# A change to a kernel

A Trainium2 kernel in raw Bass. Each change is traced through the code before it is run; then its result is given, and at the end why.

## The inputs

From the reference program:

~~~python
kernel_name = 'mk_flamingo_gated_d2_seqx_r4_0a4cf0'
~~~

The reference program's inputs, by name, type and shape:

~~~text
x: float32 [2, 1024, 256]
ctx_1024: float32 [2, 77, 256]
mask_BxS2_bf0: bool [2, 77]
g_xattn: float32 [2]
g_ffn: float32 [2]
L0_xattn_Wq: float32 [256, 256]
L0_xattn_bq: float32 [256]
L0_xattn_Wk: float32 [256, 256]
L0_xattn_bk: float32 [256]
L0_xattn_Wv: float32 [256, 256]
L0_xattn_bv: float32 [256]
L0_ffn_w_gate: float32 [768, 256]
L0_ffn_w_up: float32 [768, 256]
L0_ffn_w_down: float32 [256, 768]
L1_xattn_Wq: float32 [256, 256]
L1_xattn_bq: float32 [256]
L1_xattn_Wk: float32 [256, 256]
L1_xattn_bk: float32 [256]
L1_xattn_Wv: float32 [256, 256]
L1_xattn_bv: float32 [256]
L1_xattn_Wo: float32 [256, 256]
L1_xattn_bo: float32 [256]
L1_xattn_logit_scale: float32 [16]
L1_xattn_bias_table: float32 [257, 16]
L1_ffn_w_red: float32 [256, 16]
L1_ffn_wg: float32 [8, 16]
L1_ffn_W1: float32 [8, 256, 512]
L1_ffn_b1: float32 [8, 512]
L1_ffn_W2: float32 [8, 512, 256]
L1_ffn_b2: float32 [8, 256]
~~~

## The kernel

This version passes the check below. Parts that the changes do not touch are left out, as marked.

~~~python
import numpy as np
import concourse.bass as bass
from concourse import mybir
from contextlib import ExitStack
F32 = mybir.dt.float32
BF16 = mybir.dt.bfloat16
I16 = mybir.dt.int16
I32 = mybir.dt.int32
U8 = mybir.dt.uint8
ALU = mybir.AluOpType
ACT = mybir.ActivationFunctionType
AX = mybir.AxisListType
ds = bass.ds
P = 128
NB, S, D = 2, 1024, 256
NT = NB * S // P
TB = S // P
KEYS = 77
CH = D // P
H, HD = 16, 16
# ... lines 21 to 25 left out
F = 768
FJ = F // P
BLK = 32
QB = 512
NQB = NB * S // QB
# ... lines 31 to 38 left out
ROW = D + 2
NMR, RSTD = D, D + 1
# ... lines 41 to 52 left out
class Signals:
    def __init__(self, sem):
        self.ld_l0 = sem("ld_l0")
        self.ld_x = sem("ld_x")
        self.ld_x1 = sem("ld_x1")
        self.ld_ffn = sem("ld_ffn")
# ... lines 59 to 71 left out
        self.wq0T_ps = sem("wq0T_ps")
        self.wq0T_sb = sem("wq0T_sb")
        self.k0_ps = sem("k0_ps")
        self.k0_sb = sem("k0_sb")
        self.a0_ps = sem("a0_ps")
        self.a0_sb = sem("a0_sb")
        self.v0_ps = sem("v0_ps")
        self.v0_sb = sem("v0_sb")
# ... lines 80 to 93 left out
        self.tg_sb = sem("tg_sb")
        self.wo_sb = sem("wo_sb")
        self.wstep_sb = sem("wstep_sb")
        self.wsteps_sb = sem("wsteps_sb")
        self.wround_sb = sem("wround_sb")
        self.wq_sb = sem("wq_sb")
        self.wT_ps = sem("wT_ps")
        self.wT_sb = sem("wT_sb")
        self.mv_a = sem("mv_a")
        self.rstd_a = sem("rstd_a")
        self.keep_sb = sem("keep_sb")
# ... lines 105 to 113 stand in the diff
        self.pT0_ps = sem("pT0_ps")
        self.pT0_sb = sem("pT0_sb")
        self.o0_ps = sem("o0_ps")
        self.x1_done = sem("x1_done")
        self.mv_b = sem("mv_b")
        self.rstd_b = sem("rstd_b")
        self.y_b = sem("y_b")
        self.y2T_ps = sem("y2T_ps")
        self.y2T_sb = sem("y2T_sb")
        self.am_sb = sem("am_sb")
        self.ar_sb = sem("ar_sb")
# ... lines 125 to 127 left out
        self.gu_ps = sem("gu_ps")
        self.gu_sb = sem("gu_sb")
# ... lines 130 to 198 left out
        self.dve_step = sem("dve_step")
# ... lines 200 to 203 left out
class Chain:
    def __init__(self, eng, sem):
        self.eng, self.sem, self.base, self.n = eng, sem, 0, 0
    def mark(self, ins):
        self.n += 1
        ins.then_inc(self.sem, 1)
        return self.base + self.n
    def link(self, ins):
        self.eng.wait_ge(self.sem, self.mark(ins))
    def enter(self, i, per):
        self.done, self.per = self.base + self.n, per
        self.base, self.n = self.done + i * per, 0
    def leave(self, times):
        assert self.n == self.per, (self.n, self.per)
        self.base, self.n = self.done + times * self.per, 0
def flamingo_kernel(nc, a, out):
    ctx = ExitStack()
    with ctx:
        def sb(name, shape, dt=F32):
            return ctx.enter_context(nc.sbuf_tensor(name, shape, dt))
        def sem(name):
            return ctx.enter_context(nc.semaphore(name))
        bank = [ctx.enter_context(nc.psum_tensor(f"bank{i}", [P, 512], F32)) for i in range(8)]
        pb = [b[:, :] for b in bank]
        rows_d = nc.dram_tensor("token_rows", [NT * P, ROW], F32).ap()
        ext_d = nc.dram_tensor("bias_by_distance", [H, EXT], F32).ap()
        X = sb("x_rows", [P, NT, ROW])
        YT = sb("yT", [P, CH, NB * S])
        BIGG = sb("big_g", [P, FJ * NB * S])
        BIGU = sb("big_u", [P, FJ * NB * S])
        TMP = sb("tmp", [P, 6144])
        FW = sb("ffn_w", [P, 4608])
        GT = BIGG[:, :].rearrange("p (j n) -> p j n", j=FJ)
        UT_ = BIGU[:, :].rearrange("p (j n) -> p j n", j=FJ)
        def part(reg, off, shape, dt=F32):
            n = int(np.prod(shape[1:]))
            words = n if dt in (F32, I32) else n // 2
            v = reg[0:shape[0], off:off + words]
            if dt != F32:
                v = v.bitcast(dt)
            if len(shape) == 3:
                v = v.rearrange("p (a b) -> p a b", a=shape[1])
            if len(shape) == 4:
                v = v.rearrange("p (a b c) -> p a b c", a=shape[1], b=shape[2])
            return v
        ident = sb("ident", [P, P])
        flipb = sb("flipb", [P, P], BF16)
        ones = sb("ones", [P, P])
        onesb = sb("onesb", [P, P], BF16)
        before = sb("before", [P, P], BF16)
        headof = sb("headof", [P, 8])
        expand = part(BIGU, 10880, [H, D])
# ... lines 256 to 258 left out
        lane_i = part(BIGG, 4608, [P, P], I32)
        lane = sb("lane", [P, P], BF16)
        turn_i = part(BIGG, 4864, [P, NT], I32)
        self_i = part(BIGG, 4896, [P, NT], I32)
# ... lines 263 to 265 left out
        slot_i = part(BIGG, 4928, [P, NS, E - 1], I32)
        slot = sb("slot", [P, NS, E - 1])
        nth = sb("nth", [P, NS])
        rank_i = part(BIGG, 5120, [P, E], I32)
        rank = sb("rank", [P, E])
        gates = sb("gates", [P, 4])
        tg = sb("tg", [P, 4])
        CTX = part(BIGU, 8192, [KEYS, NB, D])
        WK0 = part(BIGU, 0, [P, CH, D])
        WQ0 = part(BIGU, 512, [P, CH, D])
        WV0 = part(BIGU, 1024, [P, CH, D])
        bq0 = sb("bq0", [P, CH])
        bk0 = sb("bk0", [P, CH])
        bv0 = part(BIGU, 8704, [1, D])
        CTXT = part(BIGU, 8960, [P, CH, NB * KEYS])
# ... lines 281 to 294 stand in the diff
        nmax = sb("nmax", [P, 4])
        den = sb("den", [P, 4])
        rden = sb("rden", [P, 4])
        WN = part(TMP, 0, [P, 18 * 8, BLK])
# ... lines 299 to 309 stand in the diff
        amP = sb("amP", [P, 2 * NQB])
        sc = sb("scalars", [P, 32])
        HF = 3 * QB
        ng = part(TMP, 0, [P, 2, HF], I16)
        sig = part(TMP, 2 * HF, [P, 2, HF])
        nz = part(TMP, 0, [P, 2, HF], I16)
        nu = part(TMP, HF, [P, 2, HF], I16)
        y3 = part(TMP, 0, [P, 4, D])
        WK1 = part(BIGU, 9280, [P, CH, D])
        WV1 = part(BIGU, 9792, [P, CH, D])
# ... lines 320 to 323 left out
        bv1 = part(BIGU, 10304, [1, D])
# ... lines 325 to 330 left out
        keep = part(BIGU, 10560, [P, NB * KEYS])
# ... lines 332 to 335 left out
        mrow = part(BIGU, 10720, [1, NB * KEYS])
# ... lines 337 to 393 left out
        mv4 = sb("mv4", [P, NT, 2])
        ve4 = sb("ve4", [P, NT])
        rstd4 = sb("rstd4", [P, NT])
# ... lines 397 to 415 left out
        def _(sp):
# ... lines 417 to 427 left out
            sp.dma_start(bq0[:, :], column(a["L0_xattn_bq"]), allow_slow_non_contiguous=True).then_inc(s.ld_l0, 16)
            sp.dma_start(bv0, row(a["L0_xattn_bv"])).then_inc(s.ld_l0, 16)
            for n, g in enumerate(("g_xattn", "g_ffn")):
                sp.dma_start(gates[:, 2 * n:2 * n + 2], row(a[g]).to_broadcast([P, 2])).then_inc(s.ld_l0, 16)
            for b in range(NB):
                sp.dma_start(X[:, b * TB:(b + 1) * TB, 0:D],
                             a["x"][b].rearrange("(t p) d -> p t d", p=P)).then_inc((s.ld_x, s.ld_x1)[b], 16)
            for n, w in enumerate(("L0_ffn_w_gate", "L0_ffn_w_up")):
                sp.dma_start(WN[:, n * 48:(n + 1) * 48, :].rearrange("p (j q) k -> p j (q k)", j=FJ),
                             a[w].rearrange("(j p) c -> p j c", p=P)).then_inc(s.ld_ffn, 16)
            sp.dma_start(WN[:, 96:144, :].rearrange("p (j q) k -> p j (q k)", j=CH),
                         a["L0_ffn_w_down"].rearrange("(j p) c -> p j c", p=P)).then_inc(s.ld_ffn, 16)
# ... lines 440 to 446 left out
            sp.dma_start(bo1[:, :], row(a["L1_xattn_bo"]).to_broadcast([P, D])).then_inc(s.ld_l1, 16)
            sp.dma_start(ls[:, :], a["L1_xattn_logit_scale"].rearrange("(h a) -> h a", a=1)).then_inc(s.ld_l1, 16)
            mask = a["mask_BxS2_bf0"].rearrange("b k -> (b k)").rearrange("(a n) -> a n", a=1)
            sp.dma_start(keep8[:, :], mask.to_broadcast([P, NB * KEYS])).then_inc(s.ld_l1, 16)
# ... lines 451 to 463 left out
            sp.wait_ge(s.p_done, 2 + 2 * NQB)
# ... lines 465 to 475 left out
            sp.dma_start(B1, row(a["L1_ffn_b1"].rearrange("e h -> (e h)")).to_broadcast([P, E * HID])).then_inc(s.ld_b1, 16)
            sp.wait_ge(s.x3_done, NT)
            sp.dma_start(B2, row(a["L1_ffn_b2"].rearrange("e h -> (e h)")).to_broadcast([P, E * D])).then_inc(s.ld_b2, 16)
            rows_t = rows_d.rearrange("(t p) c -> p t c", p=P)
            sp.wait_ge(s.ln_row, 1)
            sp.dma_start(rows_t[:, 0:TB, :], X[:, 0:TB, :]).then_inc(s.row_stored0, 16)
            sp.dma_start(rows_t[:, TB + NEAR:NT, :], X[:, TB + NEAR:NT, :]).then_inc(s.row_stored1, 16)
            sp.wait_ge(s.ln_row, 2)
            sp.dma_start(rows_t[:, TB:TB + NEAR, :], X[:, TB:TB + NEAR, :]).then_inc(s.row_stored2, 16)
        @block.gpsimd
        def _(pool):
# ... lines 487 to 489 left out
            c.link(pool.affine_select(out=ident[:, :], in_=ident[:, :], compare_op=ALU.not_equal, fill=1.0,
                                      base=0, pattern=[[-1, P]], channel_multiplier=1))
            pool.tensor_copy(onesb[:, :], ones[:, :])
            c.link(pool.memset(flipb[:, :], 0.0))
            c.link(pool.affine_select(out=flipb[:, :], in_=flipb[:, :], compare_op=ALU.not_equal, fill=1.0,
                                      base=-(P - 1), pattern=[[1, P]], channel_multiplier=1))
# ... lines 496 to 499 left out
            c.link(pool.affine_select(out=headof[:, :], in_=ones[:, 0:8], compare_op=ALU.is_ge, fill=0.0,
                                      base=0, pattern=[[-HD, 8]], channel_multiplier=1))
            c.link(pool.affine_select(out=headof[:, :], in_=headof[:, :], compare_op=ALU.is_ge, fill=0.0,
                                      base=HD - 1, pattern=[[HD, 8]], channel_multiplier=-1))
            c.link(pool.memset(expand, 1.0))
            c.link(pool.affine_select(out=expand, in_=expand, compare_op=ALU.is_ge, fill=0.0,
                                      base=0, pattern=[[1, D]], channel_multiplier=-HD))
            c.link(pool.affine_select(out=expand, in_=expand, compare_op=ALU.is_ge, fill=0.0,
                                      base=HD - 1, pattern=[[-1, D]], channel_multiplier=HD))
            c.link(pool.affine_select(out=before[:, :], in_=onesb[:, :], compare_op=ALU.is_gt, fill=0.0,
                                      base=0, pattern=[[1, P]], channel_multiplier=-1))
# ... lines 511 to 514 left out
            c.link(pool.iota(turn_i, pattern=[[1, NT]], base=1, channel_multiplier=0))
            c.link(pool.iota(self_i, pattern=[[0, NT]], base=0, channel_multiplier=1))
            c.link(pool.iota(slot_i, pattern=[[1, NS], [0, E - 1]], base=0, channel_multiplier=0))
            c.link(pool.iota(rank_i, pattern=[[-1, E]], base=E, channel_multiplier=0))
# ... lines 519 to 524 left out
            def rstds(t, mv_ready, done, per):
                pool.wait_ge(mv_ready, t + 4)
                pool.sem_inc(s.pool_past, 1)
                c.link(pool.tensor_scalar(ve[:, :], mv[:, :, 1], EPS, None, ALU.add))
                pool.tensor_tensor(rstd[:, :], ve[:, :], mhalf[:, 0:4], ALU.pow).then_inc(done, 1)
            def rstds_of(a, b, ready, done, n):
                pool.wait_ge(ready, n)
                c.link(pool.tensor_scalar(ve4[:, a:b], mv4[:, a:b, 1], EPS, None, ALU.add))
                pool.tensor_tensor(rstd4[:, a:b], ve4[:, a:b], mhalf[:, a:b], ALU.pow).then_inc(done, 1)
            def quantised(n, part_):
                b = slice(48 * n, 48 * (n + 1))
                if part_ == 0:
                    pool.wait_ge(s.wstep_sb, n + 1)
                    if n:
                        pool.wait_ge(s.wq_sb, n)
                    pool.tensor_tensor(WNI, WN[:, b, :], wrec[:, b].unsqueeze(2).to_broadcast([P, 48, BLK]),
                                       ALU.mult).then_inc(s.wsteps_sb, 1)
                else:
# ... lines 543 to 556 stand in the diff
                pool.wait_ge(s.am_sb, n)
                k = 2 * (n - 1)
# ... lines 559 to 570 stand in the diff
                if k < 2:
                    c.link(ins)
                    c.link(pool.tensor_tensor(tab0[:, :], tab0[:, :], f3[:, :, 0], ALU.subtract))
            ins.then_inc(s.const_sb, 1)
            pool.wait_ge(s.ld_ext, 16)
            c.link(pool.tensor_copy(ext[:, 0:MAXD - 1], tabT[:, 0:1].to_broadcast([H, MAXD - 1])))
# ... lines 577 to 582 stand in the diff
            for b in range(NB):
                for ci in range(CH):
                    n = (b * CH + ci) * 8
                    last = pool.tensor_tensor(KBD[:, n:n + 8, :],
                                              K1B[:, ci, b, :].unsqueeze(1).to_broadcast([P, 8, KEYS]),
                                              headof[:, :].unsqueeze(2).to_broadcast([P, 8, KEYS]), ALU.mult)
            last.then_inc(s.kbd_sb, 1)
            all_max(MZ)
            all_max(MU)
            all_max(MP)
            with pool.Fori(0, NT // 4) as i:
# ... lines 594 to 598 left out
            pool.tensor_tensor(X[:, :, 0:D], X[:, :, 0:D], bo1[:, :].unsqueeze(1).to_broadcast([P, NT, D]),
                               ALU.add).then_inc(s.bo_added, 1)
            for n in range(NEAR):
                pool.wait_ge(s.ld_near, 16 * (n + 1))
                for k in range(3):
                    ins = pool.tensor_copy(BN[:, 3 * n + k, :], bstage)
                    if k < 2:
                        c.link(ins)
                        c.link(pool.tensor_tensor(bstage, bstage, BN[:, 3 * n + k, :], ALU.subtract))
                ins.then_inc(s.near_sb, 1)
            rstds_of(0, TB, s.mv_d, s.rstd_d, TB)
            rstds_of(TB + NEAR, NT, s.mv_d, s.rstd_d, NT - NEAR)
# ... lines 611 to 637 left out
            pool.wait_ge(s.rows_out0, 16 * (NS // 2 + 1))
            pool.wait_ge(s.rows_out1, 16 * (NS // 2))
        @block.scalar
        def _(act):
            c = Chain(act, s.act_step)
            def copy(out_, in_, ready, n, done, **k):
                act.wait_ge(ready, n)
                act.activation(out_, in_, ACT.Copy, **k).then_inc(done, 1)
            act.wait_ge(s.consts, 1)
            act.wait_ge(s.ld_l0, 16 * 9)
# ... lines 648 to 684 stand in the diff
            for g in range(3):
                copy(FW[:, (3 + g) * 512:(4 + g) * 512], pb[g], s.wT_ps, g + 1, s.wT_sb)
            for q in range(NQB):
# ... lines 688 to 697 stand in the diff
            copy(V1[:, :, 0:HD], pb[7][0:KEYS, :].rearrange("p (n d) -> p n d", d=HD), s.l1_ps, V1S, s.v1_sb)
            copy(WRT, pb[0][0:G, 0:D], s.l1_ps, WRT_, s.wrT_sb)
            copy(WGNT[:, :], pb[0][0:G, D:D + E], s.l1_ps, WGT_, s.wgT_sb)
            copy(GM[:, :, 0:E], pb[1][:, 0:CH * E].rearrange("p (c e) -> p c e", c=CH), s.l1_ps, GMS, s.gm_sb)
            act.activation(warm[:, :], warm[:, :], ACT.Sigmoid)
            act.wait_ge(s.ld_const, 16 * 7)
            act.wait_ge(s.ext_stored, 16)
            act.wait_ge(s.scal_g, 1)
            with act.Fori(0, NQB) as q:
                c.enter(q, 2)
                for h in range(2):
                    act.wait_ge(s.z_done, 2 * q + h + 1)
                    n3 = ng[:, h, :].rearrange("p (j n) -> p j n", j=3)
                    c.link(act.activation(n3, GT[:, 3 * h:3 * h + 3, ds(q * QB, QB)], ACT.Copy,
                                          scale=sc[:, 13:14]))
                    act.activation(sig[:, h, :], ng[:, h, :], ACT.Sigmoid, scale=sc[:, 12:13]).then_inc(s.sig_done, 1)
                    for j in range(3 * h, 3 * h + 3):
                        copy(UT_[:, j, ds(q * QB, QB)], pb[j], s.gu_ps, FJ * (NQB + q) + j + 1, s.gu_sb)
            c.leave(NQB)
            act.wait_ge(s.scal_z, 1)
            with act.Fori(0, NQB) as q:
                for h in range(2):
                    act.wait_ge(s.p_done, 2 * q + h + 1)
                    act.activation(nz[:, h, :].rearrange("p (j n) -> p j n", j=3),
                                   GT[:, 3 * h:3 * h + 3, ds(q * QB, QB)], ACT.Copy, scale=sc[:, 15:16])
# ... lines 723 to 728 left out
            def queries(t):
                act.wait_ge(s.q_ps, t + 2)
                for ci in range(CH):
                    ins = act.activation(qT[:, ci, :], pb[4][:, ci * 2 * P:(ci + 1) * 2 * P], ACT.Identity,
                                         bias=bq1[:, ci:ci + 1])
# ... lines 734 to 753 left out
            def pair(t, first=False, last=False):
                for k in range(2 * NQ):
# ... lines 756 to 767 left out
                    act.activation(e4, e4, ACT.Exp).then_inc(s.e_exp, 1)
# ... lines 769 to 791 left out
            act.activation(LX, LX, ACT.Exp).then_inc(s.ex_sb, 1)
            firsts = [sum(GATHERS[:n]) for n in range(len(GATHERS))]
            def normalised(u, i):
# ... lines 795 to 798 left out
                act.activation(ys[:, u, :], row[:, 0:D], ACT.Identity, scale=row[:, RSTD:RSTD + 1],
                               bias=row[:, NMR:NMR + 1]).then_inc(s.ys_sb, 1)
            def transposed(u, i):
                copy(ysT[:, u, :], pb[u][:, 0:D], s.ysT_ps, 2 * i + u + 1, s.ysT_sb)
# ... lines 803 to 826 left out
        def _(dve):
            c = Chain(dve, s.dve_step)
            def stats(tiles, ready, after=None):
                if after is not None:
                    dve.wait_ge(*after)
                    dve.sem_inc(s.dve_past, 1)
                marks = [c.mark(dve.bn_stats(stat[:, u, :], x)) for u, x in enumerate(tiles)]
                dve.wait_ge(s.dve_step, marks[3])
                dve.sem_inc(s.dve_past, 1)
                for u in range(4):
                    dve.bn_aggr(mv[:, u, :], stat[:, u, :]).then_inc(ready, 1)
            def normalise(u, y, x):
# ... lines 839 to 907 stand in the diff
                if unit is None:
                    scalar(k, amax, ALU.mult, 1.0 / QMAX, ALU.max, TINY)
                    c.link(dve.reciprocal(sc[:, k + 1:k + 2], sc[:, k:k + 1]))
                else:
                    scalar(k, amax, ALU.mult, unit)
                    scalar(k, sc[:, k:k + 1], ALU.mult, 1.0 / QMAX, ALU.max, TINY)
                    c.link(dve.reciprocal(sc[:, k + 1:k + 2], sc[:, k:k + 1]))
                    scalar(k + 1, sc[:, k + 1:k + 2], ALU.mult, unit)
            dve.wait_ge(s.dve_step, c.base + c.n)
# ... lines 917 to 926 stand in the diff
            dve.tensor_reduce(wss[:, 0:1], wg2[:, :], AX.X, ALU.add).then_inc(s.wss_sb, 1)
            dve.memset(V1[:, :, HD:HD + 1], 1.0)
            dve.memset(V1[:, :, HD + 1:VE], 0.0)
            c.link(dve.tensor_scalar(WO1[:, :, :], WO1[:, :, :], tg[:, 1:2], None, ALU.mult))
            dve.tensor_scalar(bo1[:, :], bo1[:, :], tg[:, 1:2], None, ALU.mult).then_inc(s.wo_sb, 1)
            with dve.Fori(0, NQB) as q:
                c.enter(q, FJ)
                for j in range(FJ):
                    dve.wait_ge(s.gu_sb, FJ + FJ * q + j + 1)
                    c.mark(dve.tensor_reduce(amG[:, ds(FJ * q + j, 1)], GT[:, j, ds(q * QB, QB)], AX.X, ALU.max,
                                             apply_absolute_value=True))
            c.leave(NQB)
            dve.wait_ge(s.dve_step, c.base)
            dve.tensor_reduce(sc[:, 2:3], amG[:, :], AX.X, ALU.max).then_inc(s.am_sb, 1)
# ... lines 941 to 944 left out
            for ci in range(CH):
                c.link(dve.tensor_scalar(K1T[:, ci, :], pb[6][:, ci * NB * KEYS:(ci + 1) * NB * KEYS],
                                         bk1[:, ci:ci + 1], cscale[:, ci:ci + 1], ALU.add, ALU.mult))
            dve.tensor_tensor(K1T[:, :, :], K1T[:, :, :], keep.unsqueeze(1).to_broadcast([P, CH, NB * KEYS]),
                              ALU.mult).then_inc(s.k1_sb, 1)
# ... lines 950 to 952 left out
            dve.tensor_scalar(wgn[:, :], wg[:, :], wss[:, 2:3], None, ALU.mult).then_inc(s.wgn_sb, 1)
# ... lines 954 to 959 left out
            def rounded(q, h):
                dve.wait_ge(s.sig_done, 2 * q + h + 1)
                return c.mark(dve.tensor_scalar(sig[:, h, :], sig[:, h, :], (U16 - 1) / U16, MAGIC / U16,
                                                ALU.min, ALU.add))
            def gated(q, h, mark):
                dve.wait_ge(s.dve_step, mark)
                dve.scalar_tensor_tensor(GT[:, half(h), ds(q * QB, QB)], sig[:, h, :].rearrange("p (j n) -> p j n", j=3),
                                         MAGIC / U16, ng[:, h, :].rearrange("p (j n) -> p j n", j=3),
                                         ALU.subtract, ALU.mult).then_inc(s.z_done, 1)
            def largest_gated(q, h):
                dve.wait_ge(s.z_done, 2 + 2 * q + h + 1)
                c.mark(dve.tensor_reduce(amZ[:, ds(2 * q + h, 1)], GT[:, half(h), ds(q * QB, QB)], AX.XY, ALU.max,
                                         apply_absolute_value=True))
            def largest_up(q, h):
                for j in range(3 * h, 3 * h + 3):
                    dve.wait_ge(s.gu_sb, FJ + FJ * (NQB + q) + j + 1)
                    c.mark(dve.tensor_reduce(amU[:, ds(FJ * q + j, 1)], UT_[:, j, ds(q * QB, QB)], AX.X, ALU.max,
                                             apply_absolute_value=True))
# ... lines 978 to 988 left out
            dve.wait_ge(s.dve_step, c.base)
            dve.tensor_reduce(sc[:, 4:5], amZ[:, :], AX.X, ALU.max).then_inc(s.am_sb, 1)
            dve.tensor_reduce(sc[:, 6:7], amU[:, :], AX.X, ALU.max).then_inc(s.am_sb, 1)
# ... lines 992 to 999 left out
            with dve.Fori(0, NQB) as q:
                c.enter(q, 2)
                for h in range(2):
                    dve.wait_ge(s.nzu_done, 2 * q + h + 1)
                    dve.tensor_tensor(GT[:, half(h), ds(q * QB, QB)], nz[:, h, :].rearrange("p (j n) -> p j n", j=3),
                                      nu[:, h, :].rearrange("p (j n) -> p j n", j=3), ALU.mult).then_inc(s.p_done, 1)
                for h in range(2):
                    dve.wait_ge(s.p_done, 2 + 2 * q + h + 1)
                    c.mark(dve.tensor_reduce(amP[:, ds(2 * q + h, 1)], GT[:, half(h), ds(q * QB, QB)], AX.XY, ALU.max,
                                             apply_absolute_value=True))
            c.leave(NQB)
            dve.wait_ge(s.dve_step, c.base)
            dve.tensor_reduce(sc[:, 8:9], amP[:, :], AX.X, ALU.max).then_inc(s.am_sb, 1)
            dve.wait_ge(s.ar_sb, MP)
            step_of(19, sc[:, 9:10], sc[:, 18:19])
            with dve.Fori(0, 2 * NQB) as q:
                b = GT[:, :, ds(q * HB, HB)]
                dve.tensor_scalar(b, b, sc[:, 20:21], MAGIC, ALU.mult, ALU.add).then_inc(s.tq_p, 1)
            scalar(21, sc[:, 19:20], ALU.mult, tg[:, 2:3])
            with dve.Fori(0, NT // 4) as i:
                c.enter(i, 4)
                t = 4 * i
                for u in range(4):
                    dve.wait_ge(s.dn_ps, t + u + 1)
                    dve.scalar_tensor_tensor(rows(t + u), pb[u][:, 0:D], sc[:, 21:22], rows(t + u),
                                             ALU.mult, ALU.add).then_inc(s.x2_done, 1)
# ... lines 1026 to 1031 left out
            def head_out(t, u):
# ... lines 1033 to 1035 left out
                dve.tensor_tensor(att[:, u, :].rearrange("p (h d) -> p h d", d=HD), o[:, :, 0:HD],
                                  rd[:, u, :].unsqueeze(2).to_broadcast([P, H, HD]), ALU.mult).then_inc(s.att_sb, 1)
            def residual(t, tile, u):
                dve.wait_ge(s.wo_ps, t + u + 1)
                dve.tensor_tensor(rows(tile + u), pb[5][:, 0:D], rows(tile + u), ALU.add).then_inc(s.x3_done, 1)
            def moments(t, tile):
# ... lines 1042 to 1045 left out
                dve.wait_ge(s.dve_step, mk)
# ... lines 1047 to 1049 left out
                dve.wait_ge(s.dve_step, mk)
                dve.tensor_copy(mv4[:, ds(tile, 2), :], mv[:, 0:2, :]).then_inc(s.mv_d, 2)
            def pair(t, before):
                for k in range(2 * NQ):
# ... lines 1054 to 1065 left out
                    dve.tensor_tensor(e_[:, u, hq * HQK:(hq + 1) * HQK].rearrange("p (h k) -> p h k", h=HQ), s4,
                                      m4.unsqueeze(2).to_broadcast([P, HQ, KEYS]), ALU.subtract).then_inc(s.e_sub, 1)
# ... lines 1068 to 1080 left out
            def router_in(a, b):
                for p in range(a, b):
                    t = tile_at(p)
                    dve.wait_ge(s.rstd_d, 1 if p < TB else 2 if p < NT - NEAR else 3)
                    if p >= 4:
                        dve.wait_ge(s.y4T_ps, p - 3)
                    dve.tensor_scalar(y4[:, p % 4, :], X[:, t, 0:D], mv4[:, t, 0:1], rstd4[:, t:t + 1],
                                      ALU.subtract, ALU.mult).then_inc(s.y_d, 1)
# ... lines 1089 to 1098 left out
            ln_rows(TB + NEAR, NT).then_inc(s.ln_row, 1)
            router_in(4, NT - NEAR)
            dve.wait_ge(s.rstd_d, 3)
            ln_rows(TB, TB + NEAR).then_inc(s.ln_row, 1)
# ... lines 1103 to 1110 left out
            dve.tensor_tensor(LX, LG, LMB, ALU.subtract).then_inc(s.lx_sb, 1)
# ... lines 1112 to 1119 left out
            dve.tensor_scalar(coef[:, :], LM[:, :], tg[:, 3:4], None, ALU.mult).then_inc(s.coef_sb, 1)
# ... lines 1121 to 1141 left out
            dve.tensor_tensor(PLACE.rearrange("p t (k n) -> p t k n", k=KINDS),
                              IN_SLOT.unsqueeze(2).to_broadcast([P, NT, KINDS, NS]),
                              vals[:, :, :].unsqueeze(3).to_broadcast([P, NT, KINDS, NS]),
                              ALU.mult).then_inc(s.place_sb, 1)
# ... lines 1146 to 1159 left out
            dve.scalar_tensor_tensor(sid, tok, -float(P), gone, ALU.add, ALU.add).then_inc(s.owner_sb, 1)
# ... lines 1161 to 1164 left out
            def bias1(u, i):
                e = dve.value_load(EXPS[0:1, ds(2 * i + u, 1)], min_val=0, max_val=E - 1)
                dve.wait_ge(s.h_ps, 2 * i + u + 1)
                dve.tensor_tensor(hb[:, u, :], pb[2 + u], B1[:, ds(e * HID, HID)], ALU.add).then_inc(s.hb_sb, 1)
# ... lines 1169 to 1171 left out
            def result(u, i, first=False):
# ... lines 1173 to 1178 left out
                dve.scalar_tensor_tensor(res[:, u, :], ob[:, u, :], coef_s[:, ds(2 * i + u, 1)], row[:, 0:D],
                                         ALU.mult, ALU.add).then_inc(s.res_sb, 1)
# ... lines 1181 to 1201 left out
        def _(pe):
            def mm(out_, lhsT, rhs, first, last):
                return pe.matmul(out_, lhsT=lhsT, rhs=rhs, start=first, stop=last)
            pe.wait_ge(s.consts, 1)
            pe.wait_ge(s.ld_l0, 16 * 9)
            for ci in range(CH):
                for b in range(NB):
                    o = (ci * NB + b) * KEYS
                    ins = pe.transpose(pb[0][:, o:o + KEYS], CTX[:, b, ci * P:(ci + 1) * P], ident[0:KEYS, 0:KEYS])
            ins.then_inc(s.ctxT_ps, 1)
            for dj in range(CH):
                for ci in range(CH):
                    ins = pe.transpose(pb[1][:, dj * D + ci * P:dj * D + (ci + 1) * P],
                                       WQ0[:, ci, dj * P:(dj + 1) * P], ident[:, :])
            ins.then_inc(s.wq0T_ps, 1)
            def keysT(ps, w, done):
                for dj in range(CH):
                    for ci in range(CH):
                        ins = mm(ps[:, dj * NB * KEYS:(dj + 1) * NB * KEYS], w[:, ci, dj * P:(dj + 1) * P],
                                 CTXT[:, ci, :], ci == 0, ci == CH - 1)
                ins.then_inc(done, 1)
            def values(ps, w, bias, done):
                for b in range(NB):
                    for ci in range(CH):
                        mm(ps[0:KEYS, b * D:(b + 1) * D], CTXT[:, ci, b * KEYS:(b + 1) * KEYS], w[:, ci, :], ci == 0, False)
                    ins = mm(ps[0:KEYS, b * D:(b + 1) * D], ones[0:1, 0:KEYS], bias, False, True)
                ins.then_inc(done, 1)
# ... lines 1229 to 1282 stand in the diff
            src += [3072 + o * F + j * P for j in range(FJ) for o in range(CH)]
            def weightsT(w, ps):
                for k in range(4):
                    ins = pe.transpose(ps[:, k * P:(k + 1) * P], WF[:, src[4 * w + k]:src[4 * w + k] + P], ident[:, :])
                ins.then_inc(s.wT_ps, 1)
            pe.wait_ge(s.wq_sb, 1)
            for g in range(3):
                weightsT(3 + g, pb[g])
            pe.wait_ge(s.wT_sb, 3)
            def layer1_operands():
                pe.wait_ge(s.gu_sb, FJ + FJ * NQB)
                pe.wait_ge(s.wq_sb, 3)
# ... lines 1295 to 1301 left out
                for ci in range(CH):
                    ins = mm(pb[5][:, ci:ci + 1], expand[:, ci * P:(ci + 1) * P], hscale[:, :], True, True)
# ... lines 1304 to 1306 left out
                for ci in range(CH):
                    ins = pe.transpose(pb[0][0:G, ci * P:(ci + 1) * P], WR[:, ci, :], ident[:, :])
# ... lines 1309 to 1311 left out
                pe.transpose(pb[0][0:G, D:D + E], wgn[:, :], ident[0:E, 0:E]).then_inc(s.l1_ps, 1)
# ... lines 1313 to 1319 left out
            for n, w in enumerate((WGT, WUT)):
                if n:
                    layer1_operands()
                with pe.Fori(0, NQB) as q:
                    if n == 0:
                        pe.wait_ge(s.nq, q + 1)
                    for j in range(FJ):
                        pe.wait_ge(s.gu_sb, FJ * (n * NQB + q) + j + 1)
                        for ci in range(CH):
                            ins = mm(pb[j], w[:, ci, j * P:(j + 1) * P], YT[:, ci, ds(q * QB, QB)], ci == 0, ci == CH - 1)
                        ins.then_inc(s.gu_ps, 1)
# ... lines 1331 to 1351 left out
            pe.wait_ge(s.gu_sb, FJ + 2 * FJ * NQB)
# ... lines 1353 to 1357 left out
            pe.wait_ge(s.y3T_sb, 4 * NQB - 7)
# ... lines 1359 to 1456 left out
            def logits_back(g):
                pe.wait_ge(s.lT_sb, g + 1)
                pe.transpose(pb[6][:, g * P:(g + 1) * P], lT[:, g % 2, :], ident[:, :]).then_inc(s.lg_ps, 1)
# ... lines 1460 to 1545 left out
~~~

## The check

Each version is built for the chip and then run in the instruction-level simulator with its race detector on. The run must end, and the outputs must be finite and agree with the reference within bounds. A version can fail by a data race, a semaphore race, a deadlock, NaN or inf, wrong values, a read of memory that it has not written, or a refusal by the build. The simulator fills memory that was never written with NaN and refuses most reads of bytes that still belong to an earlier tile. The race detector takes semaphore waits and drains, with what follows from them, as order. Queue order serves between TensorE's matmuls and transposes, except in the row-tile case below; on another engine it does not order a compute instruction's write after an earlier compute instruction's read, whatever the distance. It also counts as data races, when nothing orders them, two engines on one PSUM bank and 32-partition quadrant, reads included; two matmuls from different row tiles of one tiling mode into one bank and quadrant; and two Pool instructions in which different Q7 cores both read or both write the same 16 partitions, the cores being counted from each operand's start partition. A wait on an engine's compute instruction covers its earlier compute instructions. Most reads of SBUF or PSUM bytes last written under another tensor's name are refused, padding included.

## Change 1, to the kernel above

~~~diff
--- before.py
+++ after.py
@@ -105,9 +105,9 @@
         self.slots_sb = sem("slots_sb")
         self.wn_sb = sem("wn_sb")
         self.scal_u = sem("scal_u")
-        self.y_a = sem("y_a")
-        self.yT_ps = sem("yT_ps")
-        self.yT_sb = sem("yT_sb")
+        self.wqm_sb = sem("wqm_sb")
+        self.xT_ps = sem("xT_ps")
+        self.xT_sb = sem("xT_sb")
         self.s0_ps = sem("s0_ps")
         self.nmax_a = sem("nmax_a")
         self.p0 = sem("p0")
@@ -281,14 +281,16 @@
         WQ0T = part(BIGU, 1536, [P, CH, D])
         K0T = part(BIGU, 2048, [P, CH, NB * KEYS])
         A0 = sb("a0", [P, CH, NB * KEYS])
-        R0 = sb("r0", [1, NB * KEYS])
         V0 = sb("v0", [KEYS, NB, D])
-        ya = part(BIGU, 3072, [P, 4, D])
+        s0 = part(BIGU, 3072, [P, 4, KEYS])
+        R0 = part(BIGU, 3392, [P, NB * KEYS])
+        wqm = part(BIGU, 3552, [P, CH])
         y2a = part(BIGU, 4096, [P, 4, D])
-        yTa = part(BIGU, 5120, [P, 4, D])
+        xTa = part(BIGU, 5120, [P, CH, 4 * P])
         pa = part(BIGU, 6144, [P, 4, KEYS])
         pTa = part(BIGU, 6528, [KEYS, 4, P])
         stat = sb("stat", [P, 4, 6])
+        stat0 = part(BIGU, 3568, [P, 4, 6])
         mv = sb("mv", [P, 4, 2])
         ve = sb("ve", [P, 4])
         rstd = sb("rstd", [P, 4])
@@ -299,11 +301,11 @@
         WUT = part(FW, 0, [P, CH, F])
         WGT = part(FW, CH * F, [P, CH, F])
         WDT = part(FW, 2 * CH * F, [P, FJ, D])
-        WNI = part(BIGG, 8192, [P, 48, BLK])
+        WNI = part(BIGU, 0, [P, 48, BLK])
         wamax = sb("wamax", [P, 144])
         wscale = sb("wscale", [P, 144])
         wrec = sb("wrec", [P, 144])
-        amY = sb("amY", [P, NT])
+        amY = sb("amY", [P, NT // 4])
         amG = sb("amG", [P, NQB * FJ])
         amU = sb("amU", [P, NQB * FJ])
         amZ = sb("amZ", [P, 2 * NQB])
@@ -543,14 +545,18 @@
                     pool.wait_ge(s.wround_sb, n + 1)
                     (pool.tensor_tensor(WN[:, b, :], WNI, wscale[:, b].unsqueeze(2).to_broadcast([P, 48, BLK]),
                                               ALU.mult)).then_inc(s.wq_sb, 1)
-            for b in range(NB):
-                rstds_of(b * TB, (b + 1) * TB, s.mv_a, s.rstd_a, (b + 1) * TB)
+            def rstds_a(g):
+                rstds_of(4 * g, 4 * g + 4, s.mv_a, s.rstd_a, 4 * g + 4)
+            rstds_a(0)
+            rstds_a(1)
             for g in range(NT // 4):
                 rstds(4 * g, s.mv_b, s.rstd_b, 2)
-                if g:
-                    quantised(g - 1, 1)
-                if g < 3:
-                    quantised(g, 0)
+                if g < 2:
+                    rstds_a(g + 2)
+                if g == 0:
+                    quantised(0, 0)
+                if g == 1:
+                    quantised(0, 1)
             pool.wait_ge(s.ld_l1, 16 * 14)
             pool.tensor_scalar(keep, keep8[:, :], -1.0, 1.0, ALU.mult, ALU.add).then_inc(s.keep_sb, 1)
             def all_max(n):
@@ -559,12 +565,13 @@
                 pool.partition_all_reduce(sc[:, k + 1:k + 2], sc[:, k:k + 1], P,
                                           bass.bass_isa.ReduceOp.max).then_inc(s.ar_sb, 1)
             all_max(MX)
+            quantised(1, 0)
             c.link(pool.tensor_scalar(mrow, mrow8[:, :], NEG, None, ALU.mult))
             mrow3 = mrow.rearrange("p (b k) -> p b k", b=NB)
             for b in range(NB):
                 pool.tensor_copy(mask16[:, b, :].rearrange("p (h k) -> p h k", h=H),
                                  mrow3[:, b, :].unsqueeze(1).to_broadcast([1, H, KEYS]))
-            pool.wait_ge(s.y2T_ps, NT)
+            pool.wait_ge(s.y2T_ps, 2 * NQB)
             for k in range(3):
                 f3 = far3[:, k, :].rearrange("p (h k) -> p h k", h=H)
                 ins = pool.tensor_copy(f3, tab0[:, :].unsqueeze(2).to_broadcast([1, H, KEYS]))
@@ -577,6 +584,9 @@
             pool.tensor_copy(ext[:, MAXD - 1:EXT], tabT[:, 0:EXT - MAXD + 1]).then_inc(s.ext_sb, 1)
             pool.wait_ge(s.wss_sb, 1)
             pool.tensor_tensor(wss[:, 1:2], wss[:, 0:1], half[:, :], ALU.pow).then_inc(s.wnorm_sb, 1)
+            quantised(1, 1)
+            quantised(2, 0)
+            quantised(2, 1)
             all_max(MG)
             pool.wait_ge(s.k1_sb, 1)
             K1B = K1T[:, :, :].rearrange("p c (b k) -> p c b k", b=NB)
@@ -648,37 +658,41 @@
             act.activation(tg[:, :], gates[:, :], ACT.Tanh).then_inc(s.tg_sb, 1)
             act.wait_ge(s.tg_sb, 1)
             copy(CTXT, pb[0][:, 0:2 * NB * KEYS].rearrange("p (c n) -> p c n", c=CH), s.ctxT_ps, 1, s.ctxT_sb)
-            copy(WQ0T, pb[1].rearrange("p (c n) -> p c n", c=CH), s.wq0T_ps, 1, s.wq0T_sb)
+            act.wait_ge(s.wqm_sb, 1)
+            for dj in range(CH):
+                act.activation(WQ0T[:, dj, :], pb[1][:, dj * D:(dj + 1) * D], ACT.Identity,
+                               bias=wqm[:, dj:dj + 1]).then_inc(s.wq0T_sb, 1)
             copy(A0[:, :, :], pb[3][:, 0:2 * NB * KEYS].rearrange("p (c n) -> p c n", c=CH), s.a0_ps, 1, s.a0_sb)
-            copy(R0[:, :], pb[3][0:1, 320:320 + NB * KEYS], s.a0_ps, 1, s.a0_sb)
+            copy(R0, pb[3][:, 320:320 + NB * KEYS], s.a0_ps, 1, s.a0_sb)
             copy(V0[:, :, :], pb[4][0:KEYS, :].rearrange("p (b n) -> p b n", b=NB), s.v0_ps, 1, s.v0_sb,
                  scale=tg[0:KEYS, 0:1])
-            def yT_out(g):
+            def xT_out(g):
+                for ci in range(CH):
+                    copy(xTa[:, ci, :], pb[ci], s.xT_ps, CH * g + ci + 1, s.xT_sb)
+            def weights0(g):
+                act.wait_ge(s.nmax_a, g + 1)
                 for u in range(4):
-                    copy(yTa[:, u, :], pb[u][:, 0:D], s.yT_ps, 4 * g + u + 1, s.yT_sb)
+                    act.activation(pa[:, u, :], s0[:, u, :], ACT.Exp, bias=nmax[:, u:u + 1],
+                                   accum_out=den[:, u:u + 1]).then_inc(s.p0, 1)
+            def weights0T(g):
+                copy(pTa.rearrange("k u p -> k (u p)"), pb[3][0:KEYS, :], s.pT0_ps, g + 1, s.pT0_sb)
             def y2T_out(g):
-                for u in range(4):
-                    t = 4 * g + u
-                    copy(YT[:, :, t * P:(t + 1) * P], pb[u][:, 0:D].rearrange("p (c n) -> p c n", c=CH),
-                         s.y2T_ps, t + 1, s.y2T_sb)
+                for ci in range(CH):
+                    copy(YT[:, ci, g * QB:(g + 1) * QB], pb[6 + ci], s.y2T_ps, CH * g + ci + 1, s.y2T_sb)
             def rounded(n):
                 act.wait_ge(s.wsteps_sb, n + 1)
                 c.link(act.activation(WNI, WNI, ACT.Copy, bias=MAGIC))
                 act.activation(WNI, WNI, ACT.Copy, bias=-MAGIC).then_inc(s.wround_sb, 1)
-            yT_out(0)
+            xT_out(0)
             for g in range(NT // 4):
-                for u in range(4):
-                    act.wait_ge(s.nmax_a, 4 * g + u + 1)
-                    act.activation(pa[:, u, :], pb[4 + u][:, 0:KEYS], ACT.Exp, bias=nmax[:, u:u + 1],
-                                   accum_out=den[:, u:u + 1]).then_inc(s.p0, 1)
+                weights0(g)
+                if g < NT // 4 - 1:
+                    xT_out(g + 1)
+                weights0T(g)
                 if g:
                     y2T_out(g - 1)
-                for u in range(4):
-                    copy(pTa[:, u, :], pb[u][0:KEYS, 0:P], s.pT0_ps, 4 * g + u + 1, s.pT0_sb)
-                if g < NT // 4 - 1:
-                    yT_out(g + 1)
-                if g:
-                    rounded(g - 1)
+                if g == 1:
+                    rounded(0)
             act.wait_ge(s.ld_l1, 16 * 14)
             act.activation(els[:, :], ls[:, :], ACT.Exp).then_inc(s.els_sb, 1)
             y2T_out(NT // 4 - 1)
@@ -688,10 +702,17 @@
                 copy(YT[:, :, q * QB:(q + 1) * QB], YT[:, :, q * QB:(q + 1) * QB], s.tq_y, q + 1, s.nq, bias=-MAGIC)
             act.sem_inc(s.gu_sb, FJ)
             act.wait_ge(s.pool_consts, 1)
-            act.wait_ge(s.wq_sb, 3)
-            with act.Fori(0, NQB) as q:
+            def gate_out(q, j):
+                copy(GT[:, j, q * QB:(q + 1) * QB], pb[j], s.gu_ps, FJ * q + j + 1, s.gu_sb)
+            for q in range(NQB):
+                if q == 1:
+                    rounded(1)
+                if q == 2:
+                    rounded(2)
+                if q == 2:
+                    act.wait_ge(s.wq_sb, 3)
                 for j in range(FJ):
-                    copy(GT[:, j, ds(q * QB, QB)], pb[j], s.gu_ps, FJ * q + j + 1, s.gu_sb)
+                    gate_out(q, j)
             for g in range(6):
                 w = g if g < 3 else g + 3
                 copy(FW[:, w * 512:(w + 1) * 512], pb[(2, 3, 4)[g % 3]], s.wT_ps, 3 + g + 1, s.wT_sb)
@@ -839,69 +860,69 @@
                 return dve.tensor_scalar(y, x, mv[:, u, 0:1], rstd[:, u:u + 1], ALU.subtract, ALU.mult)
             def rows(t):
                 return X[:, ds(t, 1), 0:D].rearrange("p a d -> p (a d)")
-            def moments0(b):
-                dve.wait_ge((s.ld_x, s.ld_x1)[b], 16)
-                for t in range(b * TB, (b + 1) * TB):
-                    if t % 4 == 0 and t:
-                        dve.wait_ge(s.mv_a, t)
-                    c.mark(dve.bn_stats(stat[:, t % 4, :], X[:, t, 0:D]))
-                    if t % 4 == 3:
-                        dve.wait_ge(s.dve_step, c.base + c.n)
-                        for u in range(t - 3, t + 1):
-                            dve.bn_aggr(mv4[:, u, :], stat[:, u % 4, :]).then_inc(s.mv_a, 1)
+            def moments0(g):
+                if g % 2 == 0:
+                    dve.wait_ge((s.ld_x, s.ld_x1)[g // 2], 16)
+                if g:
+                    dve.wait_ge(s.mv_a, 4 * g)
+                for u in range(4):
+                    c.mark(dve.bn_stats(stat0[:, u, :], X[:, 4 * g + u, 0:D]))
+                dve.wait_ge(s.dve_step, c.base + c.n)
+                for u in range(4):
+                    dve.bn_aggr(mv4[:, 4 * g + u, :], stat0[:, u, :]).then_inc(s.mv_a, 1)
+            def scores0(g):
+                b = 4 * g // TB
+                dve.wait_ge(s.rstd_a, g + 1)
+                dve.wait_ge(s.s0_ps, g + 1)
+                for u in range(4):
+                    c.mark(dve.scalar_tensor_tensor(s0[:, u, :], pb[2][:, u * KEYS:(u + 1) * KEYS],
+                                                    rstd4[:, 4 * g + u:4 * g + u + 1], R0[:, b * KEYS:(b + 1) * KEYS],
+                                                    ALU.mult, ALU.add))
+                dve.wait_ge(s.dve_step, c.base + c.n)
+                dve.tensor_reduce(nmax[:, :], s0, AX.X, ALU.max, negate=True).then_inc(s.nmax_a, 1)
             def weight_steps(n):
                 b = slice(48 * n, 48 * (n + 1))
                 c.link(dve.tensor_reduce(wamax[:, b], WN[:, b, :], AX.X, ALU.max, apply_absolute_value=True))
                 c.link(dve.tensor_scalar(wscale[:, b], wamax[:, b], 1.0 / 7.0, TINY, ALU.mult, ALU.max))
                 dve.reciprocal(wrec[:, b], wscale[:, b]).then_inc(s.wstep_sb, 1)
-            def y_in(g):
-                for t in range(4 * g, 4 * g + 4):
-                    if g:
-                        dve.wait_ge(s.yT_ps, t - 3)
-                    dve.tensor_scalar(ya[:, t % 4, :], X[:, t, 0:D], mv4[:, t, 0:1], rstd4[:, t:t + 1],
-                                      ALU.subtract, ALU.mult).then_inc(s.y_a, 1)
             def y2_in(g):
                 dve.wait_ge(s.rstd_b, g + 1)
+                if g:
+                    dve.wait_ge(s.y2T_ps, CH * g)
                 for u in range(4):
-                    if g:
-                        dve.wait_ge(s.y2T_ps, 4 * g + u - 3)
                     normalise(u, y2a[:, u, :], X[:, 4 * g + u, 0:D]).then_inc(s.y_b, 1)
-                for u in range(4):
-                    dve.wait_ge(s.y_b, 4 * g + u + 1)
-                    c.mark(dve.tensor_reduce(amY[:, 4 * g + u:4 * g + u + 1], y2a[:, u, :], AX.X, ALU.max,
-                                             apply_absolute_value=True))
-            moments0(0)
+                dve.wait_ge(s.y_b, 4 * g + 4)
+                c.mark(dve.tensor_reduce(amY[:, g:g + 1], y2a, AX.XY, ALU.max, apply_absolute_value=True))
+            dve.wait_ge(s.wq0T_ps, 1)
+            c.link(dve.tensor_reduce(wqm, pb[1].rearrange("p (c n) -> p c n", c=CH), AX.X, ALU.add))
+            dve.tensor_scalar(wqm, wqm, -1.0 / D, None, ALU.mult).then_inc(s.wqm_sb, 1)
             dve.wait_ge(s.ld_l0, 16 * 9)
             dve.wait_ge(s.k0_ps, 1)
             for ci in range(CH):
                 ins = dve.tensor_scalar(K0T[:, ci, :], pb[2][:, ci * NB * KEYS:(ci + 1) * NB * KEYS],
                                         bk0[:, ci:ci + 1], D ** -0.5, ALU.add, ALU.mult)
             ins.then_inc(s.k0_sb, 1)
-            dve.wait_ge(s.rstd_a, 1)
-            y_in(0)
+            moments0(0)
             moments0(1)
-            dve.wait_ge(s.ld_ffn, 16 * 3)
+            dve.wait_ge(s.a0_sb, 2)
+            scores0(0)
             for g in range(NT // 4):
-                for u in range(4):
-                    dve.wait_ge(s.s0_ps, 4 * g + u + 1)
-                    dve.tensor_reduce(nmax[:, u:u + 1], pb[4 + u][:, 0:KEYS], AX.X, ALU.max,
-                                      negate=True).then_inc(s.nmax_a, 1)
-                if g:
-                    y2_in(g - 1)
-                if g == TB // 4 - 1:
-                    dve.wait_ge(s.rstd_a, 2)
-                if g < NT // 4 - 1:
-                    y_in(g + 1)
-                    weight_steps(g)
+                if g == 1:
+                    dve.wait_ge(s.ld_ffn, 16 * 3)
+                    weight_steps(0)
                 dve.wait_ge(s.p0, 4 * g + 4)
                 c.link(dve.reciprocal(rden[:, :], den[:, :]))
                 for u in range(4):
                     x = X[:, 4 * g + u, 0:D]
-                    dve.wait_ge(s.o0_ps, 4 * g + u + 1)
-                    dve.scalar_tensor_tensor(x, pb[4 + u][:, 0:D], rden[:, u:u + 1], x,
+                    dve.wait_ge(s.o0_ps, 4 * g + (2 if u < 2 else 4))
+                    dve.scalar_tensor_tensor(x, pb[4 + u // 2][:, u % 2 * D:(u % 2 + 1) * D], rden[:, u:u + 1], x,
                                              ALU.mult, ALU.add).then_inc(s.x1_done, 1)
                 stats([X[:, 4 * g + u, 0:D] for u in range(4)], s.mv_b, (s.x1_done, 4 * g + 4))
-            y2_in(NT // 4 - 1)
+                if g < NT // 4 - 1:
+                    scores0(g + 1)
+                if g < 2:
+                    moments0(g + 2)
+                y2_in(g)
             def scalar(k, in_, op0, s1, op1=None, s2=None):
                 c.link(dve.tensor_scalar(sc[:, k:k + 1], in_, s1, s2, op0, op1 if op1 is not None else ALU.bypass))
             def step_of(k, amax, unit):
@@ -917,10 +938,12 @@
             dve.tensor_reduce(sc[:, 0:1], amY[:, :], AX.X, ALU.max).then_inc(s.am_sb, 1)
             dve.wait_ge(s.ar_sb, MX)
             step_of(10, sc[:, 1:2], None)
-            dve.wait_ge(s.y2T_sb, NT)
+            dve.wait_ge(s.y2T_sb, CH * NQB)
             for q in range(NQB):
                 dve.tensor_scalar(YT[:, :, q * QB:(q + 1) * QB], YT[:, :, q * QB:(q + 1) * QB], sc[:, 11:12], MAGIC,
                                   ALU.mult, ALU.add).then_inc(s.tq_y, 1)
+            weight_steps(1)
+            weight_steps(2)
             dve.wait_ge(s.els_sb, 1)
             dve.tensor_scalar(hscale[:, :], els[:, :], 4.0, HD ** -0.5, ALU.min, ALU.mult).then_inc(s.hsc_sb, 1)
             c.link(dve.tensor_tensor(wg2[:, :], wg[:, :], wg[:, :], ALU.mult))
@@ -1229,54 +1252,72 @@
             pe.wait_ge(s.ctxT_sb, 1)
             keysT(pb[2], WK0, s.k0_ps)
             values(pb[4], WV0, bv0, s.v0_ps)
-            pe.wait_ge(s.wq0T_sb, 1)
+            pe.wait_ge(s.wq0T_sb, CH)
             pe.wait_ge(s.k0_sb, 1)
             for ci in range(CH):
                 for dj in range(CH):
                     mm(pb[3][:, ci * NB * KEYS:(ci + 1) * NB * KEYS], WQ0T[:, dj, ci * P:(ci + 1) * P], K0T[:, dj, :],
                        dj == 0, dj == CH - 1)
             for dj in range(CH):
-                ins = mm(pb[3][0:1, 320:320 + NB * KEYS], bq0[:, dj:dj + 1], K0T[:, dj, :], dj == 0, dj == CH - 1)
+                ins = mm(pb[3][:, 320:320 + NB * KEYS], bq0[:, dj:dj + 1].to_broadcast([P, P]), K0T[:, dj, :],
+                         dj == 0, dj == CH - 1)
             ins.then_inc(s.a0_ps, 1)
-            pe.wait_ge(s.a0_sb, 2)
-            pe.wait_ge(s.v0_sb, 1)
             def transposed(ps, y, done):
                 for ci in range(CH):
                     ins = pe.transpose(ps[:, ci * P:(ci + 1) * P], y[:, ci * P:(ci + 1) * P], ident[:, :])
                 ins.then_inc(done, 1)
-            def y_in(g):
-                for t in range(4 * g, 4 * g + 4):
-                    pe.wait_ge(s.y_a, t + 1)
-                    transposed(pb[t % 4], ya[:, t % 4, :], s.yT_ps)
+            def x_in(g):
+                if g % 2 == 0:
+                    pe.wait_ge((s.ld_x, s.ld_x1)[g // 2], 16)
+                if g:
+                    pe.wait_ge(s.xT_sb, CH * g)
+                for ci in range(CH):
+                    for u in range(4):
+                        ins = pe.transpose(pb[ci][:, u * P:(u + 1) * P], X[:, 4 * g + u, ci * P:(ci + 1) * P], ident[:, :])
+                    ins.then_inc(s.xT_ps, 1)
+            def scores0(g):
+                sl = slice(4 * g // TB * KEYS, (4 * g // TB + 1) * KEYS)
+                pe.wait_ge(s.xT_sb, CH * (g + 1))
+                if g:
+                    pe.wait_ge(s.nmax_a, g)
+                for u in range(4):
+                    for ci in range(CH):
+                        ins = mm(pb[2][:, u * KEYS:(u + 1) * KEYS], xTa[:, ci, u * P:(u + 1) * P], A0[:, ci, sl],
+                                 ci == 0, ci == CH - 1)
+                ins.then_inc(s.s0_ps, 1)
+            def weights0T(g):
+                for u in range(4):
+                    pe.wait_ge(s.p0, 4 * g + u + 1)
+                    ins = pe.transpose(pb[3][0:KEYS, u * P:(u + 1) * P], pa[:, u, :], ident[:, :])
+                ins.then_inc(s.pT0_ps, 1)
+            def attended0(g):
+                pe.wait_ge(s.pT0_sb, g + 1)
+                if g:
+                    pe.wait_ge(s.x1_done, 4 * g)
+                for u in range(4):
+                    mm(pb[4 + u // 2][:, u % 2 * D:(u % 2 + 1) * D], pTa[:, u, :], V0[:, 4 * g // TB, :],
+                       True, True).then_inc(s.o0_ps, 1)
             def y2_in(g):
-                for t in range(4 * g, 4 * g + 4):
-                    pe.wait_ge(s.y_b, t + 1)
-                    transposed(pb[t % 4], y2a[:, t % 4, :], s.y2T_ps)
-            y_in(0)
+                pe.wait_ge(s.y_b, 4 * g + 4)
+                if g:
+                    pe.wait_ge(s.y2T_sb, CH * g)
+                for ci in range(CH):
+                    for u in range(4):
+                        ins = pe.transpose(pb[6 + ci][:, u * P:(u + 1) * P], y2a[:, u, ci * P:(ci + 1) * P], ident[:, :])
+                    ins.then_inc(s.y2T_ps, 1)
+            x_in(0)
+            pe.wait_ge(s.a0_sb, 2)
+            pe.wait_ge(s.v0_sb, 1)
             for g in range(NT // 4):
-                b = 4 * g // TB
-                sl = slice(b * KEYS, (b + 1) * KEYS)
-                for u in range(4):
-                    pe.wait_ge(s.yT_sb, 4 * g + u + 1)
-                    if g:
-                        pe.wait_ge(s.x1_done, 4 * g - 3 + u)
-                    for ci in range(CH):
-                        mm(pb[4 + u][:, 0:KEYS], yTa[:, u, ci * P:(ci + 1) * P], A0[:, ci, sl], ci == 0, False)
-                    mm(pb[4 + u][:, 0:KEYS], ones[0:1, :], R0[:, sl], False, True).then_inc(s.s0_ps, 1)
+                scores0(g)
+                if g < NT // 4 - 1:
+                    x_in(g + 1)
                 if g:
                     y2_in(g - 1)
-                for u in range(4):
-                    if g:
-                        pe.wait_ge(s.y2T_sb, 4 * g - 3 + u)
-                    pe.wait_ge(s.p0, 4 * g + u + 1)
-                    pe.transpose(pb[u][0:KEYS, 0:P], pa[:, u, :], ident[:, :]).then_inc(s.pT0_ps, 1)
-                for u in range(4):
-                    pe.wait_ge(s.pT0_sb, 4 * g + u + 1)
-                    mm(pb[4 + u][:, 0:D], pTa[:, u, :], V0[:, b, :], True, True).then_inc(s.o0_ps, 1)
-                if g < NT // 4 - 1:
-                    y_in(g + 1)
+                weights0T(g)
+                attended0(g)
             y2_in(NT // 4 - 1)
-            pe.wait_ge(s.y2T_sb, NT)
+            pe.wait_ge(s.y2T_sb, CH * NQB)
             WF = TMP[:, 0:4608]
             src = [1536 + j * D + ci * P for ci in range(CH) for j in range(FJ)]
             src += [j * D + ci * P for ci in range(CH) for j in range(FJ)]
~~~

### Trace

1. Hunks in order.
- Semaphores y_a, yT_ps and yT_sb become wqm_sb, xT_ps and xT_sb.
- BIGU parts: s0 3072..3380, R0 3392..3546, wqm 3552..3554, xTa 5120..6144, stat0 3568..3592. R0 leaves its own tensor.
- WNI moves from BIGG 8192 to BIGU 0..1536. amY shrinks to [P, 4].
- Pool: rstds_a per group; quantised(1) and (2) move behind all_max(MX); the y2T_ps wait is 8.
- ScalarE: WQ0T gets a bias, R0 is copied on 128 partitions, outputs are per group, the gate copies are unrolled with rounded(1) and rounded(2) between them.
- VectorE: wqm, moments0, scores0 and y2_in per group; weight_steps(1) and (2) later.
- TensorE: x_in on banks 0 and 1, scores0 on bank 2, weights0T on bank 3, attended0 on banks 4 and 5, y2_in on banks 6 and 7.

2. Layout. The new parts are disjoint from K0T (2048..2356), y2a (4096..5120), pa (6144..6452) and pTa (6528..7040). WNI has 48*32 = 1536 words, exactly over WK0, WQ0 and WV0. Does TensorE still read those weights? The first WNI write waits `wstep_sb` 1, which VectorE gives in g=1, after o0_ps of group 0; TensorE issued every WK0, WQ0 and WV0 read before that, and a wait covers earlier instructions. UT_ takes words 0..1536 only after `act.wait_ge(s.wq_sb, 3)`. Residents declared in left-out lines cannot be checked.

3. Algebra. pb[1] holds, at dj, the row over all 256 input channels. The reduce and `-1.0 / D` give minus the mean, and the bias centres each row. Every column of A0 then sums to zero over channels, so x·A0 equals (x − mean)·A0. scores0 multiplies by rstd4 and adds R0 = bq·K0T, with D ** -0.5 already in K0T. Values agree.

4. Bank 1 is read by VectorE and ScalarE. The latter waits `wqm_sb` 1, raised by an instruction behind a linked reduce, so the reads do not meet. TensorE waits wq0T_sb 2 before x_in(0) rewrites bank 1; bank 0 was released by ctxT_sb.

5. R0 matmul. lhsT is bq0 broadcast with step 0 along the free dimension, M=128, with a 154-column output at 320..474, inside the bank. It is a legal element step on dim 1 and K0T is the moving operand. The groups in bank 3 run one after another, so each start flag clears only finished groups' bits, as the Trainium skill's PSUM page describes. Both copies raise a0_sb to 2; TensorE and VectorE wait for 2 before A0 and R0 are read.

6. First trip. x_in(0) waits ld_x, raises xT_ps 1 and 2; ScalarE raises xT_sb to 2; scores0(0) waits 2. VectorE did moments0(0) and (1), mv_a 8, so Pool gives rstd_a 1 and 2 without further input. scores0 on VectorE waits a0_sb 2, rstd_a 1 and s0_ps 1, then writes s0, waits dve_step, reduces into nmax. The stt has one PSUM input, so the one-PSUM-input limit holds.

7. Reuse across trips. Bank 2: scores0(1) waits nmax_a 1, after VectorE's reads. xTa: xT_out(1) waits xT_ps 3, issued after scores0(0). s0, nmax: rewritten after p0 4. pa: ScalarE had pT0_ps 1 before weights0(1). pTa: weights0T(1) waits pT0_ps 2, whose transposes follow attended0(0). Bank 3: pT0_sb 1 precedes its rewrite. den: weights0(1) waits nmax_a 2, behind the linked reciprocal.

8. Banks 4 and 5: u 0,1 write bank 4 and u 2,3 bank 5. VectorE waits 4g+2 before bank 4 and 4g+4 before bank 5, so TensorE has finished each bank. attended0(g) waits x1_done 4g. Does a second start in the bank spoil the first half? Only bits are cleared, not data, and nothing accumulates later.

9. y2a: does the next trip write it before the amY reduce has read it? That reduce carries a mark; the next trip's `c.link(dve.reciprocal(...))` waits for a later mark and so covers it. TensorE's reads are covered by `y2T_ps` CH*g. mv, ve and rstd are covered by rstd_b, y_b and the next mv_b. stat0 is protected by `mv_a` 4*g.

10. Cycle check, g=0 and 1. Pool: rstds(0) on mv_b 4, rstds_a(2) on mv_a 12, quantised(0,0) on wstep_sb 1. VectorE: scores0(1), moments0(2), y2_in(0) on rstd_b 1, then weight_steps(0). No cycle. Pool then does rstds(4), rstds_a(3) on mv_a 16, quantised(0,1) on rounded(0), which ScalarE reaches after y2T_out(0). That needs TensorE's y2_in(0), whose y_b 4 is given. scores0(2) waits rstd_a 3, already given; scores0(3) waits 4, given before quantised(0,1). Last trip: y_b 16, y2T_ps 8, y2T_sb 8.

11. Late quantising. VectorE reaches weight_steps(1) after ar_sb MX and y2T_sb 8; Pool has done all_max(MX). ScalarE copies q=0 gates, then waits wsteps_sb 2. Pool's quantised(1,1) comes behind wss_sb 1, which VectorE gives before its amG loop. quantised(2,0) waits wq_sb 2, then rounded(2) at q=2, then wq_sb 3. The gate transposes need only wq_sb 1 and WN 0..48. layer1_operands waits wq_sb 3. Pool's ld_ext wait has its issuer in left-out lines.

12. GT is now written before wq_sb 3: is old WNI data hit? WNI is no longer in BIGG, and `pool_consts` guards the integer tables. Gate banks 0..5: banks 0..2 by wT_sb 3, bank 3 by pT0_sb 4, banks 4 and 5 by y_b 16, which follows x1_done 16. Banks 6 and 7 are released by y2T_sb 8.

13. amY has four columns, each the XY maximum of a group, so the final maximum is unchanged. X of group g+1 is read by x_in before VectorE changes it, ordered through s0_ps and o0_ps; groups 2 and 3 wait ld_x1.

14. No fault follows from the printed lines. The riskiest access is WNI over BIGU 0..1536 while later loads and constants are being set up; `wstep_sb` 1 and `wq_sb` 3 bound it at both ends. Residual doubt lies in unseen residents of BIGU and the step-0 stationary operand. The forecast is a pass.

Verdict before the run: it passes the check (chance of passing: 79 in 100).

### Result

The version passed the check. It also gave the right result on a Trainium2 chip.

## Why change 1 passed

A near version failed with a data race:

~~~text
RaceCondition: Single-core race (core 0)
WRITE(big_g) without proper synchronization with prior op WRITE(big_g) which is Pool instruction #56, but this WRITE is only synchronized with Pool instructions through #54.
Prior Instruction I-204 :  PL TensorTensor wait:S[wq_sb]>=1 out=[dt.float32@big_g_set+8192:[[12288, 128], [1, 1536]]] in=[dt.float32@tmp_set+1536:[[6144, 128], [1, 1536]], dt.float32@wrec_set+48:[[144, 128], [1, 48], [0, 32]]] op=AluOpType.mult  update:S[wsteps_sb]++1
[cut]
~~~

From that version to this one:

~~~diff
--- before.py
+++ after.py
@@ -302,5 +302,5 @@
         WGT = part(FW, CH * F, [P, CH, F])
         WDT = part(FW, 2 * CH * F, [P, FJ, D])
-        WNI = part(BIGG, 8192, [P, 48, BLK])
+        WNI = part(BIGU, 0, [P, 48, BLK])
         wamax = sb("wamax", [P, 144])
         wscale = sb("wscale", [P, 144])
~~~

The easiest place to break is the first trips of the gate copies. The old code held every copy behind `act.wait_ge(s.wq_sb, 3)`. The new loop waits for that only at `if q == 2`, so `gate_out` for q=0 and q=1 can run while Pool is still filling `WNI`.

With FJ=6 and 2048 columns, `GT[:, 4, 0:512]` is `big_g` words 8192 to 8704. `WNI` in the near version was `part(BIGG, 8192, ...)`, words 8192 to 9728. The message names a Pool TensorTensor with wait `wq_sb>=1`, writing `big_g_set+8192` from `tmp_set+1536`. That is the product in `quantised(1, 0)`. The later write, cut from the message, is likely ScalarE's `gate_out(0, 4)`, issued before `rounded(1)`.

`WNI = part(BIGU, 0, ...)` removes the overlap. At its new place it covers `WK0`, `WQ0` and `WV0`. Their TensorE reads precede `o0_ps` of group 0, which VectorE awaits before raising `wstep_sb` to 1, and Pool awaits that. At the other end, the `UT_` copies follow the `wq_sb` 3 wait on ScalarE.

The rule comes from the message and the check: a write over another engine's write needs a wait that covers it.

The trace in hindsight. Steps 2 and 12 decide it. Step 12 asks about the gate copies issued before `wq_sb` 3 and closes on `WNI` having left BIGG; step 2 bounds the new place with `wstep_sb` 1 and `wq_sb` 3. The near run confirms that exact hazard. The pass settles two open doubts for the check: unseen residents of BIGU, and the step-0 stationary operand `bq0[:, dj:dj + 1].to_broadcast([P, P])`. The stated right result on the chip covers that operand there too. Step 11 left Pool's `ld_ext` issuer to unprinted lines; the run ended, so it is met.

To carry over. When one wait for a whole loop is moved to a later trip, compute which words the earlier trips write, and check them against every scratch buffer that the wait had protected, then recheck both ends of the buffer's life at any new place.
